# A change to a kernel

A Trainium2 kernel in raw Bass. Each change is traced through the code before it is run; then its result is given, and at the end why.

## The inputs

From the reference program:

~~~python
kernel_name = 'mk_seq_postln_d1_jaxref_r4_981e43'
~~~

The reference program's inputs, by name, type and shape:

~~~text
L0_attn_x: float32 [32, 512, 256]
L0_attn_W_attn: float32 [256, 512]
L0_attn_b_attn: float32 [512]
L0_attn_W_k2: float32 [256, 256]
L0_attn_b_k2: float32 [256]
L0_attn_W_proj: float32 [256, 256]
L0_attn_b_proj: float32 [256]
L0_ffn_router_indices: int32 [512, 2]
L0_ffn_routing_weights: float32 [512, 8]
L0_ffn_gate_up_proj: float32 [8, 256, 512]
L0_ffn_gate_up_proj_bias: float32 [8, 512]
L0_ffn_down_proj: float32 [8, 256, 256]
L0_ffn_down_proj_bias: float32 [8, 256]
~~~

## The kernel

This version passes the check below. Parts that the changes do not touch are left out, as marked.

~~~python
from contextlib import ExitStack
import numpy as np
# ... lines 3 to 8 stand in the diff
ACT = mybir.ActivationFunctionType
P = 128
HEADS, HEAD_DIM = 16, 16
GROUP = 4
GROUPS = HEADS // GROUP
# ... lines 14 to 34 stand in the diff
          (4, 9): ("k2", 0, 4), (5, 9): ("k2", 1, 5)}
N_PIECES = len(PIECES)
RING, KEY_DEPTH, MAX_DEPTH, JUNK = 6, 2, 3, 2
FFN_SLOTS = (3, 4, 5, 7, 8, 9)
def piece_ending(place, slot, ahead, batches):
    if (place, slot) not in PIECES:
        return None
# ... lines 42 to 53 stand in the diff
    assert (tokens, width) == (512, 256) and routed == tokens and inter == width and batches > 1
    end = UNITS * batches
    n_rows = experts * inter2 // P
    last = blocks - 1
    ctx = ExitStack()
    with ctx:
        def sb(name, shape, dt=F32):
            return ctx.enter_context(nc.sbuf_tensor(name, shape, dt))
        def ps(name, cols):
            return ctx.enter_context(nc.psum_tensor(name, [P, cols], F32))
        def sem(name):
            return ctx.enter_context(nc.semaphore(name))
        ident = sb("ident", [P, P])
        wq = sb("wq", [P, halves, 2 * halves, P])
        wk2 = sb("wk2", [P, halves, halves, P])
# ... lines 69 to 97 stand in the diff
        den = sb("den", [P, blocks, GROUP])
        rden = sb("rden", [P, blocks, GROUP])
        stats = sb("stats", [P, blocks, 6])
# ... lines 101 to 103 left out
        rstd = sb("rstd", [P, 5, blocks])
        shift = sb("shift", [P, blocks])
        x1_routed = sb("x1_routed", [P, blocks, width])
        score_t = [ps(f"score_t{i}", 512) for i in range(KEY_DEPTH)]
        score = [ps(f"score{i}", 512) for i in range(MAX_DEPTH)]
        out_t = ps("out_t", 512)
# ... lines 110 to 169 stand in the diff
        EXPERTS_FROM, PER_EXPERT = 10, 6
        n_steps = EXPERTS_FROM + PER_EXPERT * (experts + 1)
        step_times = [SLOTS * u + s for u in range(ffn_first, end) for s in FFN_SLOTS]
# ... lines 173 to 190 left out
        def unit_parts(unit):
            return unit // UNITS, unit % UNITS // GROUPS, unit % GROUPS
# ... lines 193 to 219 left out
        def take_stats(e, m, t, src):
            if t == 0 and m:
                e.wait_ge(s_aggr, m)
            e.bn_stats(stats[:, t, :], src[:, t, :]).then_inc(s_stats, 1)
        def aggregate(e, m):
            e.wait_ge(s_stats, blocks * (m + 1))
            if m:
                e.wait_ge(s_ln, 7 * m)
            for t in range(blocks):
                done = e.bn_aggr(mean_var[:, t, :], stats[:, t, :])
            done.then_inc(s_aggr, 1)
# ... lines 231 to 252 stand in the diff
                b = ahead + 1
                if (place, slot) == (5, 2) and 0 <= b < batches:
                    if b == 0:
                        e.wait_ge(s_const, 2)
                    else:
# ... lines 258 to 266 stand in the diff
                        e.wait_ge(s_apply, blocks)
# ... lines 268 to 294 stand in the diff
                    e.dma_start(out[b].rearrange("(t p) c -> p t c", p=P), resid[:, :, :]).then_inc(s_out, 16)
                if step_at.get(time) == LOADS:
                    e.wait_ge(s_key, SLOTS * last_batch)
                    e.dma_start(chosen_i, router_indices.rearrange("(t p) k -> p t k", p=P)).then_inc(s_fin, 16)
                    e.dma_start(route, routing_weights.rearrange("(t p) k -> p t k", p=P)).then_inc(s_fin, 16)
                    e.dma_start(down_b[0:experts, :], b_down).then_inc(s_fin, 16)
                    e.dma_start(up_b_rows[0:n_rows, :], b_up.rearrange("x (r p) -> (x r) p", p=P)).then_inc(s_fin, 16)
# ... lines 302 to 321 left out
        def _(e):
# ... lines 323 to 337 left out
            for time in times:
                unit, slot = divmod(time, SLOTS)
                place, ahead = unit % UNITS, unit // UNITS
                if 0 <= unit < end and slot % 2:
# ... lines 342 to 344 left out
                    e.wait_ge(s_exp, time + 1)
                    e.affine_select(out=view, in_=view, compare_op=ALU.is_ge, fill=0.0, base=-unit_parts(unit)[1],
                                    pattern=[[0, runs], [0, cut], [1, P]], channel_multiplier=-1).then_inc(s_mask, 1)
                if (place, slot) == (1, 5) and 0 <= ahead - 1 < batches:
                    wide = bass.AP(bias2[:, :].tensor, bias2[:, :].offset, [list(bias2[:, :].ap[0]), [0, blocks], [1, width]])
                    if ahead == 1:
# ... lines 351 to 366 stand in the diff
                    chans = slice(g * GROUP * HEAD_DIM, (g + 1) * GROUP * HEAD_DIM)
                    y = y_sum[b % 2][:, :, chans].rearrange("p t (h d) -> p t h d", d=HEAD_DIM)
                    e.wait_ge(s_normal, done + 1)
                    if a:
                        if g == 0:
                            e.wait_ge(s_value2, GROUPS * (b + 1))
                        e.tensor_tensor(y, y, y_second[g % 2][:, :, :, :], ALU.add).then_inc(s_added, 1)
# ... lines 374 to 399 left out
        def _(e):
            e.preload_act_table_set("natural_log_exp_and_others")
            for time in times:
                unit, slot = divmod(time, SLOTS)
                place, ahead = unit % UNITS, unit // UNITS
                if 0 <= unit < end:
                    pair = time // 2
# ... lines 407 to 414 stand in the diff
                for a, b in ((0, ahead + 1), (1, ahead)):
                    if (place, slot) == ((7, 0), (3, 0))[a] and 0 <= b < batches:
# ... lines 417 to 423 stand in the diff
                    kind, hf, b, n = piece
# ... lines 425 to 461 stand in the diff
                        guess_rstd(e, first_norm(b) + second)
                for second, at in ((0, ((4, 8), (5, 0), (5, 2), (5, 4))), (1, ((6, 8), (7, 0), (7, 2), (7, 4)))):
                    if (place, slot) in at and second <= b < batches:
# ... lines 465 to 490 left out
                if made and made[2] == 1:
                    n = halves * made[0] + made[1]
                    e.wait_ge(s_fsig, n + 1)
                    e.activation(sigm[n % 2], sigm[n % 2], ACT.Ln).then_inc(s_finv, 1)
                    e.wait_ge(s_finv, 2 * n + 1)
                    e.activation(sigm[n % 2], sigm[n % 2], ACT.Exp, scale=-1.0).then_inc(s_finv, 1)
            guess_rstd(e, NORMS - 1)
            for t in range(blocks):
                apply_norm(e, NORMS - 1, t, result, ffn)
# ... lines 500 to 507 stand in the diff
                for h in range(GROUP):
                    n, col = BANK_OF[h, kb]
                    pair = (SLOTS * unit + n) // 2
                    at = n % 2 * 512 + col + first - P * kb
                    if h == 0 or BANK_OF[h, kb][0] // 2 != BANK_OF[h - 1, kb][0] // 2:
                        e.wait_ge(s_mask, pair + 1)
                    done = e.matmul(out_t[32 * h:32 * h + 32, first:first + count], value[:, kb, GROUP * g + h, :],
                                    prob[pair % RING][:, at:at + count], start=start, stop=stop, skip_group_check=True)
                done.then_inc(s_pv, 1)
# ... lines 517 to 553 stand in the diff
                        e.wait_ge(s_value2, GROUPS * b + g + 1)
                    elif g == 0:
                        e.wait_ge(s_value1, b + 1)
                    if unit:
                        e.wait_ge(s_heads, unit)
# ... lines 559 to 564 left out
                    if slot == 2:
                        weigh(unit - 1, 2, 2 * P, 2 * P, stop=True)
                if slot == 5 and 0 <= unit - 1 < end:
                    e.wait_ge(s_heads, unit)
# ... lines 569 to 577 stand in the diff
                for c in range(halves):
                    piece = piece_ending(place, slot + 1 - c, ahead, batches)
# ... lines 580 to 589 stand in the diff
                                e.wait_ge(s_attended, 2 * ahead)
# ... lines 591 to 619 stand in the diff
                    for hf in range(halves):
# ... lines 621 to 627 stand in the diff
                                done = e.transpose(misc[:, t * P:(t + 1) * P], y_sum[b % 2][:, t, hf * P:(hf + 1) * P], ident[:, :])
                            done.then_inc(s_yt_pe, 1)
                    for pair in range(2):
                        for j in range(2):
                            if (place, slot) == (2 + pair, 3 + j):
# ... lines 633 to 639 stand in the diff
                                    done = e.matmul(misc[:, j * width:(j + 1) * width], y_t[:, c, t * P:(t + 1) * P], wp[:, c, :],
                                                    start=(c == 0), stop=(c == halves - 1))
                                if j:
                                    done.then_inc(s_proj, 1)
# ... lines 644 to 689 left out
                if made:
# ... lines 691 to 696 left out
                    if (ex, pair) != (0, 0):
                        e.wait_ge(s_facc, 2 * (2 * ex + pair))
                    for j in range(2):
                        t = 2 * pair + j
                        for c in range(halves):
                            done = e.matmul(banks[DOWN][:, j * width:(j + 1) * width], inner[ex % 2][:, c, t * P:(t + 1) * P],
                                            down_w[ex % 2][:, c, :], start=(c == 0), stop=(c == halves - 1))
# ... lines 704 to 728 stand in the diff
                if 0 <= unit + LEAD < end:
                    b, a, g = unit_parts(unit + LEAD)
                    number = time + SLOTS * LEAD
                    for i, (h, qb, col) in enumerate(MAX_BANKS[slot]):
                        head, n = GROUP * g + h, P * (qb + 1)
                        mask = mask_first[:, :] if a and qb == 0 else mask_rows[a][:, tokens - n:tokens]
                        count = MAX_BEFORE[SLOTS] * (unit + LEAD) + MAX_BEFORE[slot] + i
                        if i == 0:
                            e.wait_ge(s_qry, number + 1)
# ... lines 738 to 769 stand in the diff
                    sums = heads[:, :, :, HEAD_DIM]
                    chans = slice(g * GROUP * HEAD_DIM, (g + 1) * GROUP * HEAD_DIM)
                    y = y_sum[b % 2][:, :, chans].rearrange("p t (h d) -> p t h d", d=HEAD_DIM)
                    wide = bass.AP(rden[:, :, :].tensor, rden[:, :, :].offset,
                                   [list(rden[:, :, :].ap[0]), [GROUP, blocks], [1, GROUP], [0, HEAD_DIM]])
                    e.wait_ge(s_turned, unit)
                    if a:
                        e.tensor_scalar(den[:, :, :], sums, 1e-30, None, ALU.max).then_inc(s_den, 1)
# ... lines 778 to 860 left out
                if made and made[2] == 1:
# ... lines 862 to 865 left out
                        e.wait_ge(s_fdn, 2 * (ex - 1))
                    e.tensor_tensor(inner[ex % 2][:, fb, :], lift[n % 2], sigm[n % 2], ALU.mult).then_inc(s_finner, 1)
            e.wait_ge(s_facc, 4 * experts)
# ... lines 869 to 884 stand in the diff
    args.append(nc.dram_tensor("layer_out", shape, F32, kind="ExternalOutput").ap())
    build_layer(nc, *args)
    result = run_bass_kernel_spmd(nc, [arrays], core_ids=[0])
    return result.results[0]["layer_out"]
~~~

## The check

Each version is built for the chip and then run in the instruction-level simulator with its race detector on. The run must end, and the outputs must be finite and agree with the reference within bounds. A version can fail by a data race, a semaphore race, a deadlock, NaN or inf, wrong values, a read of memory that it has not written, or a refusal by the build. The simulator fills memory that was never written with NaN and refuses most reads of bytes that still belong to an earlier tile.

## Change 1, to the kernel above

~~~diff
--- before.py
+++ after.py
@@ -3,6 +3,7 @@
 import concourse.bass as bass
 from concourse import mybir
 F32 = mybir.dt.float32
+F32R = mybir.dt.float32r
 BF16 = mybir.dt.bfloat16
 I32 = mybir.dt.int32
 ALU = mybir.AluOpType
@@ -14,21 +15,22 @@
 UNITS = 2 * GROUPS
 SLOTS = 10
 LEAD = 5
-PARTS_Q = (0, 0, 1, 0, 2, 1)
-PARTS_K = (0, 1, 0, 2, 0, 1)
+HIGH, LOW = 0, 1
+PARTS_Q = (HIGH, HIGH, LOW)
+PARTS_K = (HIGH, LOW, HIGH)
 TERMS = len(PARTS_Q)
 SCORE_ROWS = TERMS * HEAD_DIM
-MAX_PARTS = 3
+MAX_PARTS = 2
+SIDES, SIDE = 2, 64
 MASKED = -1e30
 LN_EPS = 1e-5
 HUGE = 3e38
-TWO_ONES = np.array([0x3F803F80], np.uint32).view(np.float32).item()
 SWIGLU_ALPHA, LIMIT = 1.702, 7.0
 KEY_BANKS = [[(h, 0, 0)] for h in range(4)] + [[(h, 3, 0), (h, 1, 128)] for h in range(4)] + [
-    [(0, 2, 0), (1, 2, 256)], [(2, 2, 0), (3, 2, 256)]]
+    [(0, 2, 0), (2, 2, 256)], [(1, 2, 0), (3, 2, 256)]]
 BANK_OF = {(h, kb): (n, col) for n, parts in enumerate(KEY_BANKS) for h, kb, col in parts}
-MAX_BANKS = [[(h, 3, 0)] for h in range(4)] + [[(h, 2, 0), (h, 0, 384)] for h in range(4)] + [
-    [(0, 1, 0), (1, 1, 256)], [(2, 1, 0), (3, 1, 256)]]
+MAX_BANKS = [[(h, 3, 0)] for h in (1, 0, 3, 2)] + [[(h, 2, 0), (h, 0, 384)] for h in (1, 0, 3, 2)] + [
+    [(1, 1, 0), (3, 1, 256)], [(0, 1, 0), (2, 1, 256)]]
 MAX_BEFORE = [sum(len(b) for b in MAX_BANKS[:n]) for n in range(SLOTS + 1)]
 TRIANGLES = [(512, 2, 1), (512, 2, 1), (512, 2, 2), (512, 2, 2), (256, 4, 1)]
 PIECES = {(7, 9): ("k", 0, 0), (0, 9): ("q", 0, 1), (1, 9): ("k", 1, 2), (2, 9): ("q", 1, 3),
@@ -42,12 +44,13 @@
     kind, hf, turn = PIECES[place, slot]
     b = ahead + (2 if place == UNITS - 1 else 1)
     return (kind, hf, b, N_PIECES * b + turn) if 0 <= b < batches else None
-def build_layer(nc, x, w_attn, b_attn, w_k2, b_k2, w_proj, b_proj,
+def build_layer(nc, x, x_turned, w_attn, b_qk, w_k2, w_proj, b_proj,
                 router_indices, routing_weights, w_up, b_up, w_down, b_down, out):
     batches, tokens, width = x.shape
     blocks = tokens // P
     halves = width // P
-    heads_half = HEADS // halves
+    pairs = HEADS // SIDES
+    pairs_half = pairs // halves
     experts, _, inter2 = w_up.shape
     inter = inter2 // 2
     routed = router_indices.shape[0]
@@ -69,29 +72,29 @@
         wp = sb("wp", [P, halves, width])
         bias_qk = sb("bias_qk", [P, 3 * halves])
         bias2 = sb("bias2", [P, width])
-        stack_q = [sb(f"stack_q{i}", [P, HEADS, tokens], BF16) for i in range(2)]
-        stack_k = [sb(f"stack_k{i}", [P, HEADS, tokens], BF16) for i in range(2)]
-        stack_k2 = [sb(f"stack_k2{i}", [P, HEADS, tokens], BF16) for i in range(2)]
+        stacks_at = nc.sbuf_base
+        stack_q = [sb(f"stack_q{i}", [P, pairs, tokens], F32R) for i in range(2)]
+        stack_k = [sb(f"stack_k{i}", [P, pairs, tokens], F32R) for i in range(2)]
+        stack_k2 = [sb(f"stack_k2{i}", [P, pairs, tokens], F32R) for i in range(2)]
+        prob_at = nc.sbuf_base
         prob = [sb(f"prob{i}", [P, 1024]) for i in range(RING)]
+        ones = nc.alloc_sbuf_tensor_at("ones", [2 * MAX_PARTS, pairs, tokens], F32R, offset=prob_at)
         value1 = sb("value1", [P, blocks, HEADS, 32])
         value2 = sb("value2", [P, blocks, HEADS, 32])
-        x_in = [sb(f"x_in{i}", [P, blocks, width]) for i in range(2)]
+        x_in = sb("x_in", [P, blocks, width])
         x_next = sb("x_next", [P, blocks, width])
         resid = sb("resid", [P, blocks, width])
         y_sum = [sb(f"y_sum{i}", [P, blocks, width]) for i in range(2)]
         y_second = [sb(f"y_second{i}", [P, blocks, GROUP, HEAD_DIM]) for i in range(2)]
         y_t = sb("y_t", [P, halves, tokens])
-        x_t = sb("x_t", [P, halves, tokens])
+        x_t = [sb(f"x_t{i}", [P, halves, tokens]) for i in range(2)]
         heads_t = sb("heads_t", [P, tokens])
-        part_h = [sb(f"part_h{i}", [P, tokens], BF16) for i in range(2)]
-        part_m = [sb(f"part_m{i}", [P, tokens], BF16) for i in range(2)]
-        part_l = [sb(f"part_l{i}", [P, tokens], BF16) for i in range(2)]
-        part_r = [sb(f"part_r{i}", [P, tokens]) for i in range(2)]
-        max_cols = [sb(f"max_cols{i}", [P, 2, HEADS, blocks]) for i in range(2)]
-        neg_h = sb("neg_h", [64, P], BF16)
-        neg_m = sb("neg_m", [64, P], BF16)
-        neg_l = sb("neg_l", [64, P], BF16)
-        neg_r = sb("neg_r", [64, P])
+        part_f = [sb(f"part_f{i}", [P, tokens]) for i in range(2)]
+        part_h = [sb(f"part_h{i}", [P, tokens], F32R) for i in range(2)]
+        part_l = [sb(f"part_l{i}", [P, tokens], F32R) for i in range(2)]
+        max_cols = [sb(f"max_cols{i}", [P, 2, SIDES, pairs, blocks]) for i in range(2)]
+        neg_h = sb("neg_h", [64, P], F32R)
+        neg_l = sb("neg_l", [64, P], F32R)
         mask_rows = [sb(f"mask_rows{i}", [P, tokens], BF16) for i in range(2)]
         mask_first = sb("mask_first", [P, P], BF16)
         junk = [sb(f"junk{i}", [P, tokens], BF16) for i in range(JUNK)]
@@ -110,60 +113,54 @@
         misc = ps("misc", 512)
         turn = ps("turn", 512)
         s_weights, s_rows, s_next, s_resid, s_out = (sem(f"s_{n}") for n in ("weights", "rows", "next", "resid", "out"))
-        s_x = [sem(f"s_x{i}") for i in range(2)]
+        s_x, s_xt = sem("s_x"), [sem(f"s_xt{i}") for i in range(2)]
         s_stack = {(kind, hf): sem(f"s_stack_{kind}{hf}") for kind in ("q", "k", "k2") for hf in range(halves)}
         s_maxrow = [sem(f"s_maxrow{i}") for i in range(2)]
-        s_const, s_ones, s_sorted, s_bias_t, s_bias = (sem(f"s_{n}") for n in ("const", "ones", "sorted", "bias_t", "bias"))
-        s_key, s_qry, s_pv, s_turned, s_xt_pe, s_piece, s_yt_pe, s_proj, s_neg_pe = (
-            sem(f"s_{n}") for n in ("key", "qry", "pv", "turned", "xt_pe", "piece", "yt_pe", "proj", "neg_pe"))
-        s_exp, s_heads, s_xt, s_high, s_mid, s_yt, s_negh, s_negm, s_rstd, s_apply = (
-            sem(f"s_{n}") for n in ("exp", "heads", "xt", "high", "mid", "yt", "negh", "negm", "rstd", "apply"))
-        s_max, s_rest, s_negr, s_value1, s_den, s_rden, s_normal, s_attended, s_stats, s_aggr = (
-            sem(f"s_{n}") for n in ("max", "rest", "negr", "value1", "den", "rden", "normal", "attended", "stats", "aggr"))
-        s_mask, s_low, s_negl, s_value2, s_added, s_biased, s_ln = (
-            sem(f"s_{n}") for n in ("mask", "low", "negl", "value2", "added", "biased", "ln"))
+        s_const, s_ones, s_bias = (sem(f"s_{n}") for n in ("const", "ones", "bias"))
+        s_key, s_qry, s_pv, s_turned, s_piece, s_yt_pe, s_proj, s_neg_pe = (
+            sem(f"s_{n}") for n in ("key", "qry", "pv", "turned", "piece", "yt_pe", "proj", "neg_pe"))
+        s_exp, s_heads, s_full, s_yt, s_negh, s_rstd, s_apply = (
+            sem(f"s_{n}") for n in ("exp", "heads", "full", "yt", "negh", "rstd", "apply"))
+        s_max, s_negl, s_value1, s_den, s_rden, s_normal, s_attended, s_stats, s_aggr = (
+            sem(f"s_{n}") for n in ("max", "negl", "value1", "den", "rden", "normal", "attended", "stats", "aggr"))
+        s_mask, s_split, s_value2, s_added, s_biased, s_ln = (
+            sem(f"s_{n}") for n in ("mask", "split", "value2", "added", "biased", "ln"))
         s_fin, s_fbias = sem("s_fin"), sem("s_fbias")
         s_fup = [sem(f"s_fup{i}") for i in range(2)]
         s_fdown = [sem(f"s_fdown{i}") for i in range(2)]
         s_fturn, s_fcopy, s_coef, s_fadd, s_fgu, s_fgate, s_flift, s_fexp, s_fsig, s_finv, s_fglu, s_finner, s_fdn, s_facc = (
             sem(f"s_{n}") for n in ("fturn", "fcopy", "coef", "fadd", "fgu", "fgate", "flift", "fexp", "fsig", "finv",
                                     "fglu", "finner", "fdn", "facc"))
-        raw_attn = prob[0][:, :].rearrange("p (h n) -> p h n", h=halves)
-        raw_k2 = prob[1][:, 0:halves * width].rearrange("p (h n) -> p h n", h=halves)
-        raw_bias = prob[2][:, 0:width]
-        bias_rows = prob[3][0:3 * halves, 0:P]
-        bias_sorted = prob[3][0:3 * halves, P:2 * P]
-        WEIGHTS = 6 * 16
+        WEIGHTS = 5 * 16
         spare = batches % 2
         last_batch = UNITS * (batches - 1)
         ffn_first = last_batch + UNITS - LEAD
         banks = [score[i][:, :] for i in range(MAX_DEPTH)]
         GATE, UP, DOWN = range(3)
-        def in_stack(stack, first, shape):
-            n = int(np.prod(shape))
-            flat = stack[spare][:, :, :].rearrange("p h t -> p (h t)")[:, 2 * first:2 * (first + n)].bitcast(F32)
-            names = "abcd"[:len(shape)]
-            sizes = dict(zip(names, shape))
-            return flat.rearrange(f"p ({' '.join(names)}) -> p {' '.join(names)}", **sizes)
+        def over_stack(name, stack, first, shape, dt=F32):
+            at = stacks_at + (2 * stack + spare) * pairs * tokens * 4 + 4 * first
+            return nc.alloc_sbuf_tensor_at(name, [P, *shape], dt, offset=at)[:, :] if len(shape) == 1 else \
+                nc.alloc_sbuf_tensor_at(name, [P, *shape], dt, offset=at)[:, :, :]
+        Q, K, K2 = range(3)
         weight_cols = halves * (inter2 + width)
-        up_w = [in_stack(stack_k, i * weight_cols, (halves, inter2)) for i in range(2)]
-        down_w = [in_stack(stack_k, i * weight_cols + halves * inter2, (halves, width)) for i in range(2)]
-        x1_t = in_stack(stack_k, 2 * weight_cols, (halves, tokens))
-        gate = [in_stack(stack_q, (0 + i) * tokens, (tokens,)) for i in range(2)]
-        sigm = [in_stack(stack_q, (2 + i) * tokens, (tokens,)) for i in range(2)]
-        lift = [in_stack(stack_q, (4 + i) * tokens, (tokens,)) for i in range(2)]
-        ffn = in_stack(stack_q, 6 * tokens, (blocks, width))
-        inner = [in_stack(stack_k2, 2048 + halves * tokens * i, (halves, tokens)) for i in range(2)]
-        down_b = in_stack(stack_k2, 0, (width,))
-        up_b = in_stack(stack_k2, 256, (experts * inter2 // P,))
-        chosen = in_stack(stack_k2, 512, (blocks, 2))
-        same = in_stack(stack_k2, 528, (blocks, 2))
-        route = in_stack(stack_k2, 544, (blocks, experts))
-        coef = in_stack(stack_k2, 576, (blocks, experts))
-        coef_t = in_stack(stack_k2, 1024, (tokens,))
-        up_b_rows = in_stack(stack_k2, 1536, (P,))
-        chosen_i = in_stack(stack_k2, 1664, (blocks, 2)).bitcast(I32)
-        up_b_odd = in_stack(stack_k2, 1792, (n_rows,))
+        up_w = [over_stack(f"up_w{i}", K, i * weight_cols, (halves, inter2)) for i in range(2)]
+        down_w = [over_stack(f"down_w{i}", K, i * weight_cols + halves * inter2, (halves, width)) for i in range(2)]
+        x1_t = over_stack("x1_t", K, 2 * weight_cols, (halves, tokens))
+        gate = [over_stack(f"gate{i}", Q, (0 + i) * tokens, (tokens,)) for i in range(2)]
+        sigm = [over_stack(f"sigm{i}", Q, (2 + i) * tokens, (tokens,)) for i in range(2)]
+        lift = [over_stack(f"lift{i}", Q, (4 + i) * tokens, (tokens,)) for i in range(2)]
+        ffn = over_stack("ffn", Q, 6 * tokens, (blocks, width))
+        inner = [over_stack(f"inner{i}", K2, 2048 + halves * tokens * i, (halves, tokens)) for i in range(2)]
+        down_b = over_stack("down_b", K2, 0, (width,))
+        up_b = over_stack("up_b", K2, 256, (experts * inter2 // P,))
+        chosen = over_stack("chosen", K2, 512, (blocks, 2))
+        same = over_stack("same", K2, 528, (blocks, 2))
+        route = over_stack("route", K2, 544, (blocks, experts))
+        coef = over_stack("coef", K2, 576, (blocks, experts))
+        coef_t = over_stack("coef_t", K2, 1024, (tokens,))
+        up_b_rows = over_stack("up_b_rows", K2, 1536, (P,))
+        chosen_i = over_stack("chosen_i", K2, 1664, (blocks, 2), I32)
+        up_b_odd = over_stack("up_b_odd", K2, 1792, (n_rows,))
         gates_rows = up_b_rows[0:n_rows, :].rearrange("r (c two) -> r two c", two=2)
         result = x1_t.rearrange("p h (t c) -> p (h t) c", c=width)
         LOADS, X1_0, X1_1, UP_BIAS, COEF, DOWN_BIAS = 0, 2, 3, 4, 6, 8
@@ -231,22 +228,21 @@
         block = ctx.enter_context(nc.Block())
         @block.sync
         def _(e):
-            e.dma_start(raw_attn, w_attn.rearrange("(h p) n -> p h n", p=P)).then_inc(s_weights, 16)
-            e.dma_start(raw_k2, w_k2.rearrange("(h p) n -> p h n", p=P)).then_inc(s_weights, 16)
+            e.dma_start(x_t[0][:, :, :], x_turned[0].rearrange("(h p) t -> p h t", p=P)).then_inc(s_xt[0], 16)
+            e.dma_start(wq[:, :, :, :], w_attn.rearrange("(h p) (w n) -> p h w n", p=P, n=P)).then_inc(s_weights, 16)
+            e.dma_start(bias_qk[:, :], b_qk).then_inc(s_weights, 16)
+            e.dma_start(wk2[:, :, :, :], w_k2.rearrange("(h p) (w n) -> p h w n", p=P, n=P)).then_inc(s_weights, 16)
+            R, M = SCORE_ROWS, MAX_PARTS
+            e.wait_ge(s_ones, 2)
+            for side in range(SIDES):
+                for i in range(2):
+                    e.dma_start(stack_k[i][SIDE * side + R:SIDE * side + R + M, :, :].bitcast(F32), ones[0:M, :, :].bitcast(F32)).then_inc(s_rows, 16)
+                    e.dma_start(stack_k2[i][SIDE * side + R + M:SIDE * side + R + 2 * M, :, :].bitcast(F32), ones[0:M, :, :].bitcast(F32)).then_inc(s_rows, 16)
+                    e.dma_start(stack_k2[i][SIDE * side + R:SIDE * side + R + M, :, :].bitcast(F32), ones[M:2 * M, :, :].bitcast(F32)).then_inc(s_rows, 16)
+            e.dma_start(x_t[1][:, :, :], x_turned[1].rearrange("(h p) t -> p h t", p=P)).then_inc(s_xt[1], 16)
+            e.dma_start(x_in[:, :, :], x[0].rearrange("(t p) c -> p t c", p=P)).then_inc(s_x, 16)
             e.dma_start(wp[:, :, :], w_proj.rearrange("(h p) n -> p h n", p=P)).then_inc(s_weights, 16)
-            e.dma_start(raw_bias, b_proj.rearrange("(o n) -> o n", o=1).to_broadcast([P, width])).then_inc(s_weights, 16)
-            e.dma_start(prob[3][0:2 * halves, 0:P], b_attn.rearrange("(r p) -> r p", p=P)).then_inc(s_weights, 16)
-            e.dma_start(prob[3][2 * halves:3 * halves, 0:P], b_k2.rearrange("(r p) -> r p", p=P)).then_inc(s_weights, 16)
-            R, M = SCORE_ROWS, MAX_PARTS
-            ones = stack_k2[0][R + M:R + 2 * M, :, :]
-            e.wait_ge(s_ones, 1)
-            e.dma_start(stack_k[0][R:R + M, :, :], ones).then_inc(s_rows, 16)
-            e.dma_start(stack_k[1][R:R + M, :, :], ones).then_inc(s_rows, 16)
-            e.dma_start(stack_k2[1][R + M:R + 2 * M, :, :], ones).then_inc(s_rows, 16)
-            e.wait_ge(s_ones, 2)
-            e.dma_start(stack_k2[1][R:R + M, :, :], stack_k2[0][R:R + M, :, :]).then_inc(s_rows, 16)
-            for b in range(2):
-                e.dma_start(x_in[b][:, :, :], x[b].rearrange("(t p) c -> p t c", p=P)).then_inc(s_x[b], 16)
+            e.dma_start(bias2[:, :], b_proj.rearrange("(o n) -> o n", o=1).to_broadcast([P, width])).then_inc(s_weights, 16)
             for time in times:
                 unit, slot = divmod(time, SLOTS)
                 place, ahead = unit % UNITS, unit // UNITS
@@ -258,9 +254,13 @@
                         e.wait_ge(s_value2, GROUPS * b)
                     e.dma_start(x_next[:, 0:last, :], x[b, 1:1 + last * P, :].rearrange("(t p) c -> p t c", p=P)).then_inc(s_next, 16)
                     e.dma_start(x_next[0:P - 1, last, :], x[b, 1 + last * P:tokens, :]).then_inc(s_next, 16)
-                    if b + 2 < batches:
+                    if b + 1 < batches:
                         e.wait_ge(s_value1, b + 1)
-                        e.dma_start(x_in[b % 2][:, :, :], x[b + 2].rearrange("(t p) c -> p t c", p=P)).then_inc(s_x[b % 2], 16)
+                        e.dma_start(x_in[:, :, :], x[b + 1].rearrange("(t p) c -> p t c", p=P)).then_inc(s_x, 16)
+                b = ahead + 3
+                if (place, slot) == (6, 0) and 2 <= b < batches:
+                    e.wait_ge(s_piece, N_PIECES * (b - 1))
+                    e.dma_start(x_t[b % 2][:, :, :], x_turned[b].rearrange("(h p) t -> p h t", p=P)).then_inc(s_xt[b % 2], 16)
                 b = ahead - 1
                 if (place, slot) == (1, 0) and 0 <= b < batches:
                     if b == 1:
@@ -268,27 +268,31 @@
                     elif b > 1:
                         e.wait_ge(s_out, 16 * (b - 1))
                     e.dma_start(resid[:, :, :], x[b].rearrange("(t p) c -> p t c", p=P)).then_inc(s_resid, 16)
-                ended = time - 6
+                ended = time - 5
                 piece = piece_ending(ended // SLOTS % UNITS, ended % SLOTS, ended // SLOTS // UNITS, batches)
                 if piece:
                     kind, hf, b, n = piece
                     stack = {"q": stack_q, "k": stack_k, "k2": stack_k2}[kind][b % 2]
-                    parts = part_h[n % 2], part_m[n % 2], part_l[n % 2]
-                    e.wait_ge(s_low, n + 1)
+                    parts = part_h[n % 2], part_l[n % 2]
+                    e.wait_ge(s_split, 2 * n + 2)
                     if b >= 2:
                         reader = UNITS * (b - 2) + (0 if kind == "k" else GROUPS) + (hf + 1) * GROUPS // halves - 1
                         e.wait_ge(s_key, SLOTS * (reader + 1))
                     for term, part in enumerate(PARTS_Q if kind == "q" else PARTS_K):
-                        e.dma_start(stack[term * HEAD_DIM:(term + 1) * HEAD_DIM, hf * heads_half:(hf + 1) * heads_half, :],
-                                    parts[part][:, :]).then_inc(s_stack[kind, hf], 16)
+                        for side in range(SIDES):
+                            row = SIDE * side + term * HEAD_DIM
+                            e.dma_start(stack[row:row + HEAD_DIM, hf * pairs_half:(hf + 1) * pairs_half, :].bitcast(F32),
+                                        parts[part][SIDE * side:SIDE * (side + 1), :].bitcast(F32)).then_inc(s_stack[kind, hf], 16)
                 for a, b in ((0, ahead + 1), (1, ahead)):
                     if (place, slot) == ((7, 2), (3, 2))[a] and 0 <= b < batches:
                         e.wait_ge(s_negl, 2 * b + a + 1)
                         if b >= 2:
                             e.wait_ge(s_key, SLOTS * UNITS * (b - 1))
-                        for part, tile in enumerate((neg_h, neg_m, neg_l)):
-                            row = SCORE_ROWS + MAX_PARTS * a + part
-                            e.dma_start(stack_q[b % 2][row:row + 1, :, :], tile[:, :]).then_inc(s_maxrow[a], 16)
+                        for part, tile in enumerate((neg_h, neg_l)):
+                            for side in range(SIDES):
+                                row = SIDE * side + SCORE_ROWS + MAX_PARTS * a + part
+                                e.dma_start(stack_q[b % 2][row:row + 1, :, :].bitcast(F32),
+                                            tile[32 * side:32 * (side + 1), :].bitcast(F32)).then_inc(s_maxrow[a], 16)
                 b = ahead - 1
                 if (place, slot) == (7, 5) and 1 <= b < batches:
                     e.wait_ge(s_apply, blocks * (first_norm(b) + 2))
@@ -351,16 +355,17 @@
                         e.wait_ge(s_bias, 1)
                     e.wait_ge(s_resid, 16 * ahead)
                     e.tensor_tensor(resid[:, :, :], resid[:, :, :], wide, ALU.add).then_inc(s_biased, 1)
-                ended = time - 5
+                ended = time - 3
                 piece = piece_ending(ended // SLOTS % UNITS, ended % SLOTS, ended // SLOTS // UNITS, batches)
                 if piece:
                     n, i = piece[3], piece[3] % 2
-                    e.wait_ge(s_mid, n + 1)
-                    e.tensor_tensor(part_l[i][:, :], part_r[i][:, :], part_m[i][:, :], ALU.subtract).then_inc(s_low, 1)
-                for a, b in ((0, ahead + 1), (1, ahead)):
-                    if (place, slot) == ((7, 2), (3, 2))[a] and 0 <= b < batches:
-                        e.wait_ge(s_negm, 2 * b + a + 1)
-                        e.tensor_tensor(neg_l[:, :], neg_r[:, :], neg_m[:, :], ALU.subtract).then_inc(s_negl, 1)
+                    e.wait_ge(s_full, n + 1)
+                    if n >= 2:
+                        was, was_hf = [v[:2] for v in PIECES.values() if v[2] == (n - 2) % N_PIECES][0]
+                        e.wait_ge(s_stack[was, was_hf], 16 * TERMS * SIDES * ((n - 2) // N_PIECES + 1))
+                    e.tensor_copy(part_h[i][:, :], part_f[i][:, :]).then_inc(s_split, 1)
+                    e.wait_ge(s_split, 2 * n + 1)
+                    e.tensor_tensor(part_l[i][:, :], part_f[i][:, :], part_h[i][:, :].bitcast(F32), ALU.subtract).then_inc(s_split, 1)
                 done = unit - 2
                 if slot == 0 and 0 <= done < end:
                     b, a, g = unit_parts(done)
@@ -407,8 +412,6 @@
                     if slot % 2 == 0 and pair >= RING:
                         u, k = divmod(pair - RING, SLOTS // 2)
                         e.wait_ge(s_pv, GROUP * u + (1, 1, 3, 3, 4)[k])
-                    if time < RING and slot == 0:
-                        e.wait_ge(s_bias, 1)
                     e.wait_ge(s_key, time + 1)
                     e.activation(prob[pair % RING][:, slot % 2 * 512:slot % 2 * 512 + 512], score_t[time % KEY_DEPTH][:, :], ACT.Exp,
                                  scale=1.0 / np.sqrt(HEAD_DIM).item()).then_inc(s_exp, 1)
@@ -417,7 +420,7 @@
                         m = 2 * b + a
                         e.wait_ge(s_neg_pe, m + 1)
                         if m:
-                            e.wait_ge(s_maxrow[1 - a], 48 * (b + a))
+                            e.wait_ge(s_maxrow[1 - a], 16 * MAX_PARTS * SIDES * (b + a))
                         e.activation(neg_h[:, :], turn[0:64, 0:P], ACT.Copy, scale=-1.0).then_inc(s_negh, 1)
                 piece = piece_ending(place, slot, ahead, batches)
                 if piece:
@@ -425,37 +428,20 @@
                     column = {"q": hf, "k": halves + hf, "k2": 2 * halves + hf}[kind]
                     e.wait_ge(s_piece, n + 1)
                     if n >= 2:
-                        was, was_hf, turn_of = [v for v in PIECES.values() if v[2] == (n - 2) % N_PIECES][0]
-                        e.wait_ge(s_stack[was, was_hf], 16 * TERMS * ((n - 2) // N_PIECES + 1))
-                    e.activation(part_h[n % 2][:, :], misc[:, :], ACT.Identity, bias=bias_qk[:, column:column + 1]).then_inc(s_high, 1)
+                        e.wait_ge(s_split, 2 * (n - 1))
+                    e.activation(part_f[n % 2][:, :], misc[:, :], ACT.Identity, bias=bias_qk[:, column:column + 1]).then_inc(s_full, 1)
                 if slot == 3 and 0 <= unit - 1 < end:
                     e.wait_ge(s_pv, GROUP * unit)
                     if unit >= 2:
                         e.wait_ge(s_turned, unit - 1)
                     e.activation(heads_t[:, :], out_t[:, :], ACT.Copy).then_inc(s_heads, 1)
                 for hf in range(halves):
-                    if (place, slot) == ((7, 3), (7, 6))[hf] and 0 <= ahead + 2 < batches:
-                        b = ahead + 2
-                        e.wait_ge(s_xt_pe, halves * b + hf + 1)
-                        if b:
-                            e.wait_ge(s_piece, N_PIECES * b)
-                        e.activation(x_t[:, hf, :], misc[:, :], ACT.Copy).then_inc(s_xt, 1)
                     if (place, slot) == ((1, 3), (1, 6))[hf] and 0 <= ahead - 1 < batches:
                         b = ahead - 1
                         e.wait_ge(s_yt_pe, halves * b + hf + 1)
                         if b:
                             e.wait_ge(s_proj, 2 * b)
                         e.activation(y_t[:, hf, :], misc[:, :], ACT.Copy).then_inc(s_yt, 1)
-                ended = time - 5
-                piece = piece_ending(ended // SLOTS % UNITS, ended % SLOTS, ended // SLOTS // UNITS, batches)
-                if piece:
-                    n = piece[3]
-                    e.wait_ge(s_rest, n + 1)
-                    e.activation(part_m[n % 2][:, :], part_r[n % 2][:, :], ACT.Copy).then_inc(s_mid, 1)
-                for a, b in ((0, ahead + 1), (1, ahead)):
-                    if (place, slot) == ((7, 2), (3, 2))[a] and 0 <= b < batches:
-                        e.wait_ge(s_negr, 2 * b + a + 1)
-                        e.activation(neg_m[:, :], neg_r[:, :], ACT.Copy).then_inc(s_negm, 1)
                 b = ahead - 1
                 for second, at in ((0, (4, 5)), (1, (6, 5))):
                     if (place, slot) == at and second <= b < batches:
@@ -500,8 +486,6 @@
         @block.tensor
         def _(e):
             e.wait_ge(s_const, 11)
-            e.wait_ge(s_sorted, 1)
-            e.transpose(misc[:, 0:3 * halves], bias_sorted, ident[0:3 * halves, 0:3 * halves]).then_inc(s_bias_t, 1)
             def weigh(unit, kb, first, count, start=False, stop=False):
                 b, a, g = unit_parts(unit)
                 value = value2 if a else value1
@@ -517,37 +501,48 @@
             for time in times:
                 unit, slot = divmod(time, SLOTS)
                 place, ahead = unit % UNITS, unit // UNITS
-                if 0 <= unit < end:
+                here, later = 0 <= unit < end, 0 <= unit + LEAD < end
+                if here:
                     b, a, g = unit_parts(unit)
-                    keys = (stack_k2 if a else stack_k)[b % 2]
-                    rows = SCORE_ROWS + MAX_PARTS * (a + 1)
                     if slot == 0 and g == 0:
                         if unit == 0:
-                            e.wait_ge(s_rows, 64)
-                        e.wait_ge(s_maxrow[a], 48 * (b + 1))
+                            e.wait_ge(s_rows, 12 * 16)
+                        e.wait_ge(s_maxrow[a], 16 * MAX_PARTS * SIDES * (b + 1))
                     if time >= KEY_DEPTH:
                         e.wait_ge(s_exp, time - KEY_DEPTH + 1)
-                    for h, kb, col in KEY_BANKS[slot]:
-                        head, n = GROUP * g + h, tokens - P * kb
-                        done = e.matmul(score_t[time % KEY_DEPTH][:, col:col + n], keys[0:rows, head, kb * P:(kb + 1) * P],
-                                        stack_q[b % 2][0:rows, head, kb * P:tokens], start=True, stop=True)
-                    done.then_inc(s_key, 1)
-                if 0 <= unit + LEAD < end:
+                if later:
                     b, a, g = unit_parts(unit + LEAD)
-                    keys = (stack_k2 if a else stack_k)[b % 2]
                     number = time + SLOTS * LEAD
                     if slot == 0 and g % (GROUPS // halves) == 0:
                         hf = g * halves // GROUPS
-                        e.wait_ge(s_stack["q", hf], 16 * TERMS * (b + 1))
-                        e.wait_ge(s_stack["k2" if a else "k", hf], 16 * TERMS * (b + 1))
+                        e.wait_ge(s_stack["q", hf], 16 * TERMS * SIDES * (b + 1))
+                        e.wait_ge(s_stack["k2" if a else "k", hf], 16 * TERMS * SIDES * (b + 1))
                     if number >= MAX_DEPTH:
                         u, n = divmod(number - MAX_DEPTH, SLOTS)
                         e.wait_ge(s_max, MAX_BEFORE[SLOTS] * u + MAX_BEFORE[n + 1])
-                    for h, qb, col in MAX_BANKS[slot]:
-                        head, n = GROUP * g + h, P * (qb + 1)
-                        done = e.matmul(score[number % MAX_DEPTH][:, col:col + n], stack_q[b % 2][0:SCORE_ROWS, head, qb * P:(qb + 1) * P],
-                                        keys[0:SCORE_ROWS, head, 0:n], start=True, stop=True)
-                    done.then_inc(s_qry, 1)
+                for i in range(2):
+                    if here and i < len(KEY_BANKS[slot]):
+                        b, a, g = unit_parts(unit)
+                        h, kb, col = KEY_BANKS[slot][i]
+                        pair, side = divmod(GROUP * g + h, SIDES)
+                        rows = slice(SIDE * side, SIDE * side + SCORE_ROWS + MAX_PARTS * (a + 1))
+                        keys = (stack_k2 if a else stack_k)[b % 2]
+                        n = tokens - P * kb
+                        done = e.matmul(score_t[time % KEY_DEPTH][:, col:col + n], keys[rows, pair, kb * P:(kb + 1) * P],
+                                        stack_q[b % 2][rows, pair, kb * P:tokens], start=True, stop=True)
+                        if i == len(KEY_BANKS[slot]) - 1:
+                            done.then_inc(s_key, 1)
+                    if later and i < len(MAX_BANKS[slot]):
+                        b, a, g = unit_parts(unit + LEAD)
+                        h, qb, col = MAX_BANKS[slot][i]
+                        pair, side = divmod(GROUP * g + h, SIDES)
+                        rows = slice(SIDE * side, SIDE * side + SCORE_ROWS)
+                        keys = (stack_k2 if a else stack_k)[b % 2]
+                        n = P * (qb + 1)
+                        done = e.matmul(score[number % MAX_DEPTH][:, col:col + n], stack_q[b % 2][rows, pair, qb * P:(qb + 1) * P],
+                                        keys[rows, pair, 0:n], start=True, stop=True)
+                        if i == len(MAX_BANKS[slot]) - 1:
+                            done.then_inc(s_qry, 1)
                 if slot == 6 and 0 <= unit < end:
                     b, a, g = unit_parts(unit)
                     if a:
@@ -569,9 +564,9 @@
                     if unit >= 2:
                         e.wait_ge(s_normal, unit - 1)
                     if place == 0 and ahead < batches:
-                        e.wait_ge(s_negr, 2 * ahead + 1)
+                        e.wait_ge(s_negl, 2 * ahead + 1)
                     if place == 4:
-                        e.wait_ge(s_negr, 2 * ahead + 2)
+                        e.wait_ge(s_negl, 2 * ahead + 2)
                     for t in range(blocks):
                         done = e.transpose(turn[:, t * P:(t + 1) * P], heads_t[:, t * P:(t + 1) * P], ident[:, :])
                     done.then_inc(s_turned, 1)
@@ -580,10 +575,12 @@
                     if piece:
                         kind, hf, b, n = piece
                         if c == 0:
+                            if n == 0:
+                                e.wait_ge(s_weights, WEIGHTS)
                             if n % N_PIECES == 0:
-                                e.wait_ge(s_xt, halves * (b + 1))
+                                e.wait_ge(s_xt[b % 2], 16 * (b // 2 + 1))
                             if n:
-                                e.wait_ge(s_rest, n)
+                                e.wait_ge(s_full, n)
                             if place == 1 and ahead >= 1:
                                 e.wait_ge(s_yt, halves * ahead)
                             if place == 4 and ahead >= 1:
@@ -591,29 +588,15 @@
                             if place == 2 and ahead >= 1:
                                 e.wait_ge(s_attended, 2 * ahead - 1)
                         w = wk2[:, c, hf, :] if kind == "k2" else wq[:, c, hf + (0 if kind == "q" else halves), :]
-                        done = e.matmul(misc[:, :], w, x_t[:, c, :], start=(c == 0), stop=(c == halves - 1))
+                        done = e.matmul(misc[:, :], w, x_t[b % 2][:, c, :], start=(c == 0), stop=(c == halves - 1))
                         if c == halves - 1:
                             done.then_inc(s_piece, 1)
-                for hf in range(halves):
-                    if (place, slot) == ((7, 2), (7, 5))[hf] and 0 <= ahead + 2 < batches:
-                        b = ahead + 2
-                        if hf == 0:
-                            e.wait_ge(s_x[b % 2], 16 * (b // 2 + 1))
-                            if b:
-                                e.wait_ge(s_rest, N_PIECES * b)
-                            else:
-                                e.wait_ge(s_bias, 1)
-                        else:
-                            e.wait_ge(s_xt, halves * b + 1)
-                        for t in range(blocks):
-                            done = e.transpose(misc[:, t * P:(t + 1) * P], x_in[b % 2][:, t, hf * P:(hf + 1) * P], ident[:, :])
-                        done.then_inc(s_xt_pe, 1)
                 for a, b in ((0, ahead + 1), (1, ahead)):
                     if (place, slot) == ((7, 0), (3, 0))[a] and 0 <= b < batches:
                         e.wait_ge(s_max, MAX_BEFORE[SLOTS] * (UNITS * b + GROUPS * (a + 1)))
                         if unit >= 2:
                             e.wait_ge(s_normal, unit - 1)
-                        e.transpose(turn[0:64, 0:P], max_cols[b % 2][:, a, :, :].rearrange("p h q -> p (h q)"),
+                        e.transpose(turn[0:64, 0:P], max_cols[b % 2][:, a, :, :, :].rearrange("p s h q -> p (s h q)"),
                                     ident[:, :]).then_inc(s_neg_pe, 1)
                 b = ahead - 1
                 if 0 <= b < batches:
@@ -621,7 +604,7 @@
                         if (place, slot) == ((1, 2), (1, 5))[hf]:
                             if hf == 0:
                                 e.wait_ge(s_added, GROUPS * (b + 1))
-                                e.wait_ge(s_rest, min(N_PIECES * (b + 2) + 2, N_PIECES * batches))
+                                e.wait_ge(s_full, min(N_PIECES * (b + 2) + 2, N_PIECES * batches))
                             else:
                                 e.wait_ge(s_yt, halves * b + 1)
                             for t in range(blocks):
@@ -633,7 +616,7 @@
                                 t = 2 * pair + j
                                 if j == 0:
                                     e.wait_ge(s_yt, halves * (b + 1))
-                                    e.wait_ge(s_rest, min(N_PIECES * (b + 2) + 3 + pair, N_PIECES * batches))
+                                    e.wait_ge(s_full, min(N_PIECES * (b + 2) + 3 + pair, N_PIECES * batches))
                                     if pair:
                                         e.wait_ge(s_attended, 2 * b + 1)
                                 for c in range(halves):
@@ -704,25 +687,13 @@
                     done.then_inc(s_fdn, 1)
         @block.vector
         def _(e):
-            R = SCORE_ROWS
-            rows = lambda n: stack_k2[0][R:R + n, :, :].rearrange("p h t -> p (h t)").bitcast(F32)
-            e.memset(rows(2 * MAX_PARTS), TWO_ONES).then_inc(s_ones, 1)
+            e.memset(ones[0:2 * MAX_PARTS, :, :], 0.0).then_inc(s_ones, 1)
             e.wait_ge(s_ones, 1)
-            e.memset(rows(MAX_PARTS), 0.0).then_inc(s_ones, 1)
+            e.memset(ones[0:MAX_PARTS, :, :], 1.0).then_inc(s_ones, 1)
             e.wait_ge(s_const, 11)
             e.memset(mask_first[0:1, 0:1], 0.0)
             e.wait_ge(s_weights, WEIGHTS)
-            for piece in range(2 * halves):
-                e.tensor_copy(wq[:, :, piece, :].rearrange("p c (d h) -> p c d h", d=HEAD_DIM),
-                              raw_attn[:, :, piece * P:(piece + 1) * P].rearrange("p c (h d) -> p c d h", d=HEAD_DIM))
-            for hf in range(halves):
-                e.tensor_copy(wk2[:, :, hf, :].rearrange("p c (d h) -> p c d h", d=HEAD_DIM),
-                              raw_k2[:, :, hf * P:(hf + 1) * P].rearrange("p c (h d) -> p c d h", d=HEAD_DIM))
-            e.tensor_tensor(bias2[:, :], raw_bias, raw_bias, ALU.add)
-            e.tensor_copy(bias_sorted.rearrange("r (d h) -> r d h", d=HEAD_DIM),
-                          bias_rows.rearrange("r (h d) -> r d h", d=HEAD_DIM)).then_inc(s_sorted, 1)
-            e.wait_ge(s_bias_t, 1)
-            e.tensor_copy(bias_qk[:, :], misc[:, 0:3 * halves]).then_inc(s_bias, 1)
+            e.tensor_tensor(bias2[:, :], bias2[:, :], bias2[:, :], ALU.add).then_inc(s_bias, 1)
             for time in times:
                 unit, slot = divmod(time, SLOTS)
                 place, ahead = unit % UNITS, unit // UNITS
@@ -738,32 +709,22 @@
                         if count >= JUNK:
                             e.wait_ge(s_max, count - JUNK + 1)
                         e.tensor_tensor_reduce(junk[count % JUNK][:, 0:n], score[number % MAX_DEPTH][:, col:col + n], mask, 1.0, -3e38,
-                                               ALU.add, ALU.max, max_cols[b % 2][:, a, head, qb:qb + 1]).then_inc(s_max, 1)
+                                               ALU.add, ALU.max, max_cols[b % 2][:, a, head % SIDES, head // SIDES, qb:qb + 1]).then_inc(s_max, 1)
                 if (place, slot) == (5, 2) and 0 <= ahead + 1 < batches:
                     b = ahead + 1
-                    e.wait_ge(s_x[b % 2], 16 * (b // 2 + 1))
+                    e.wait_ge(s_x, 16 * (b + 1))
                     if b:
                         e.wait_ge(s_pv, GROUP * (UNITS * (b - 1) + GROUPS))
                     e.tensor_copy(value1[:, :, :, 0:HEAD_DIM],
-                                  x_in[b % 2][:, :, :].rearrange("p t (h d) -> p t h d", d=HEAD_DIM)).then_inc(s_value1, 1)
-                ended = time - 1
-                piece = piece_ending(ended // SLOTS % UNITS, ended % SLOTS, ended // SLOTS // UNITS, batches)
-                if piece:
-                    kind, hf, b, n = piece
-                    column = {"q": hf, "k": halves + hf, "k2": 2 * halves + hf}[kind]
-                    e.wait_ge(s_high, n + 1)
-                    if n >= 2:
-                        e.wait_ge(s_low, n - 1)
-                    e.scalar_tensor_tensor(out=part_r[n % 2][:, :], in0=misc[:, :], scalar=bias_qk[:, column:column + 1],
-                                           in1=part_h[n % 2][:, :], op0=ALU.add, op1=ALU.subtract).then_inc(s_rest, 1)
+                                  x_in[:, :, :].rearrange("p t (h d) -> p t h d", d=HEAD_DIM)).then_inc(s_value1, 1)
                 for a, b in ((0, ahead + 1), (1, ahead)):
                     if (place, slot) == ((7, 1), (3, 1))[a] and 0 <= b < batches:
                         m = 2 * b + a
                         e.wait_ge(s_negh, m + 1)
                         if m:
-                            e.wait_ge(s_negl, m)
-                        e.scalar_tensor_tensor(out=neg_r[:, :], in0=turn[0:64, 0:P], scalar=-1.0, in1=neg_h[:, :],
-                                               op0=ALU.mult, op1=ALU.subtract).then_inc(s_negr, 1)
+                            e.wait_ge(s_maxrow[1 - a], 16 * MAX_PARTS * SIDES * (b + a))
+                        e.scalar_tensor_tensor(out=neg_l[:, :], in0=turn[0:64, 0:P], scalar=-1.0, in1=neg_h[:, :].bitcast(F32),
+                                               op0=ALU.mult, op1=ALU.subtract).then_inc(s_negl, 1)
                 if slot == 6 and 0 <= unit - 1 < end:
                     b, a, g = unit_parts(unit - 1)
                     heads = turn[:, :].rearrange("p (t h w) -> p t h w", t=blocks, h=GROUP)
@@ -869,16 +830,26 @@
             for t in range(blocks):
                 take_stats(e, NORMS - 1, t, ffn)
             aggregate(e, NORMS - 1)
-NAMES = ["L0_attn_x", "L0_attn_W_attn", "L0_attn_b_attn", "L0_attn_W_k2", "L0_attn_b_k2", "L0_attn_W_proj",
+NAMES = ["L0_attn_x", "x_turned", "L0_attn_W_attn", "b_qk", "L0_attn_W_k2", "L0_attn_W_proj",
          "L0_attn_b_proj", "L0_ffn_router_indices", "L0_ffn_routing_weights", "L0_ffn_gate_up_proj",
          "L0_ffn_gate_up_proj_bias", "L0_ffn_down_proj", "L0_ffn_down_proj_bias"]
+def by_side(a):
+    lead, n = a.shape[:-1], a.shape[-1] // (HEADS * HEAD_DIM)
+    a = a.reshape(*lead, n, 2, HEADS // 4, SIDES, HEAD_DIM)
+    return np.moveaxis(a, -3, -1).reshape(*lead, -1)
 def kernel(**inputs):
     import concourse.bacc as bacc
     from concourse.bass_utils import run_bass_kernel_spmd
     nc = bacc.Bacc("TRN2", target_bir_lowering=False, num_devices=1)
+    laid = dict(inputs)
+    laid["x_turned"] = np.swapaxes(np.asarray(inputs["L0_attn_x"]), 1, 2)
+    laid["L0_attn_W_attn"] = by_side(np.asarray(inputs["L0_attn_W_attn"]))
+    laid["L0_attn_W_k2"] = by_side(np.asarray(inputs["L0_attn_W_k2"]))
+    rows = [by_side(np.asarray(inputs[n])).reshape(-1, P) for n in ("L0_attn_b_attn", "L0_attn_b_k2")]
+    laid["b_qk"] = np.concatenate(rows).T
     arrays, args = {}, []
     for name in NAMES:
-        a = np.ascontiguousarray(inputs[name])
+        a = np.ascontiguousarray(laid[name])
         arrays[name] = a
         args.append(nc.dram_tensor(name, a.shape, mybir.dt.from_np(a.dtype), kind="ExternalInput").ap())
     shape = arrays["L0_attn_x"].shape
~~~

### Trace

Step 1. Hunks in order.
- Constants: F32R, PARTS_Q/K of 3 terms, SCORE_ROWS 48, MAX_PARTS 2, SIDES 2, SIDE 64; bank tables regrouped by head parity.
- Signature: `x_turned`, `b_qk` added.
- SBUF: F32R stacks of 8 pairs, `ones` over prob, one `x_in`, two `x_t`, part_f/h/l, neg_h/l, max_cols by side.
- Semaphores: s_xt per buffer, s_full, s_split; s_rest, s_negr, s_negm, s_mid, s_low gone. FFN views become `over_stack` tensors.
- SP: loads, ones rows, x_turned loads, stack and maxrow DMAs.
- Pool: split into high and low; its neg_l subtraction removed.
- ACT: part_f written; x_t copy, part_m and neg_m blocks removed.
- PE: row tiles by side, interleaved key and max matmuls, waits renamed, x transposes removed.
- DVE: ones memsets, bias2, neg_l direct; part_r removed.
- Host: `by_side`, x transpose, b_qk.

Step 2. Host layout. W_attn (256,512) reshapes to (256,2,2,4,2,16); `np.moveaxis(a, -3, -1)` gives n, half, side, dim, pair, so a column within a half is 64*side + 4*dim + pair. The DMA takes 64 partitions into `stack[row:row + HEAD_DIM, hf*4:(hf+1)*4, :]`: dim, then pair. Head = 8*half + 2*pair + side, which matches `divmod(GROUP * g + h, SIDES)`. b_qk is 4+2 rows transposed to [128,6], the shape of bias_qk. The columns agree.

Step 3. Score rows. K rows hold H,L,H against Q rows H,H,L: HH, HL, LH. For a=0 the matmul reads 50 rows, 48 and 49 being maxima times ones. For a=1 it reads 52: k2 rows 48-49 are 0, rows 50-51 are 1. `ones[M:2 * M]` keeps 0.0 and `ones[0:M]` is 1.0, ordered by s_ones. Every row has a writer.

Step 4. Do two row tiles write one PSUM bank together? Key slots 4-7 use one head; slot 8 holds heads 0,2 and slot 9 heads 1,3. Max slot 8 holds 1,3 and slot 9 holds 0,2. Within a slot each bank sees one parity, hence one row tile (0 or 64). Reuse waits on s_exp or s_max. The Trainium skill's PSUM page, which reports errors for different row tiles in one bank and quadrant, is respected.

Step 5. `ones` takes 8*512*4 = 16384 B over prob[0..3]. Could exp overwrite it early? PE waits `s_rows, 12 * 16` (2 sides * 2 * 3 DMAs) before the first key matmul, and exp waits s_key. That replaces the removed s_bias wait. WEIGHTS = 80 counts w_attn, b_qk, w_k2, w_proj and b_proj; PE waits for it at piece 0, ahead of ACT's bias_qk read.

Step 6. x_t: load of b=2 is at (6,0), ahead=-1, after s_piece 6, which is batch 0's six pieces. PE waits s_xt[0] at 32. For b=3: s_piece 12, s_xt[1] at 32. PE reaches (5,9) without needing SP's (6,0), so no cycle. x_in: load b+1 waits s_value1 b+1, and DVE waits 16*(b+1).

Step 7. Pieces. n=0: ACT sets s_full 1, Pool sets s_split 1 then 2, SP waits 2. n=2: ACT waits s_split 2 (part_f[0] free), Pool waits s_stack 16*3*2 = 96 for piece 0 (part_h, part_l free). n=8: (8-2)//6+1 = 2, so 192. Each piece issues 6 DMAs = 96. misc's only piece reader is ACT, and PE waits s_full n. Stack overwrite waits s_key of the last reader. Counts agree.

Step 8. Max rows: 2 parts * 2 sides * 16 = 64, as in `16 * MAX_PARTS * SIDES`. max_cols flattens to side*32 + pair*4 + qb, and `tile[32 * side:32 * (side + 1)]` fits. neg_h and neg_l both wait on the earlier maxrow DMAs. The DVE neg_l has one PSUM input, `turn`, which is legal.

Step 9. Spaces and views. Stacks stay at 16 KiB each; x_in loses 4 KiB and x_t gains 4; parts gain 2 KiB, negs lose 256 B. Growth is small and the complete sum is not printed. K view: 2*1536 + 1024 = 4096 floats, exactly one stack. Whether each engine accepts F32R outputs is not stated by the Trainium skill; nothing printed contradicts it.

Step 10. `turn` after removal of ACT's neg_m. Readers of the max transpose are now ACT at (3,0)/(7,0) and DVE at (3,1)/(7,1): `in0=turn[0:64, 0:P]`. The next PE write is the heads transpose at slot 5 of the same place, 3 or 7 (after unit -1, that of unit 1). What orders it behind DVE? Its waits are s_heads unit, s_normal unit-1, and s_negl only for place 0 or 4. s_normal unit-1 comes from DVE slot 6 of the previous unit, before neg_l. s_heads comes from ACT at slot 3. Before the change ACT at slot 2 waited s_negr for neg_m, so s_heads carried the order. That wait is gone; ACT's slot 3 now implies only its own neg_h read.

Step 11. Another path is s_max. At (7,5) PE's max matmul waits for DVE's maxima of three slots earlier, slot 2, which follow neg_l in DVE's FIFO. That closes place 7: its last case has unit+5 = last_batch+4 < end. For place 3 in earlier batches it also closes. In the last batch at place 3, unit + LEAD = last_batch + 8 = end, so `later` is False and this s_max wait does not exist.

Step 12. Other paths in that last case. Key matmuls wait s_exp; exp waits s_key and s_pv, neither from DVE. Proj at (3,3) waits `s_attended, 2 * b + 1`; in ordinary batches the piece matmul at (2,8) waits the same value before PE can issue (3,0), so that DVE op cannot lie behind neg_l, which needs (3,0). s_full, s_yt and s_mask give nothing visible from DVE. s_maxrow[1], through SP and s_negl, is awaited at place 4 slot 0, too late. FFN steps begin at (3,3); their PE code stands after the slot-5 transposes, and some of it is left out, as are some Pool lines. On the printed lines PE's write of turn[:, 0:128] and DVE's neg_l read of turn[0:64, 0:P] in the last batch have no order. It is also one bank, shared by two engines.

Step 13. The layout, counts and deadlock checks close. The remaining fault is the lost ordering of `turn` at (3,5) of the last batch: DVE is lightly loaded there, so values would probably survive, but a detector of unordered accesses should report it. The forecast is a data race; the residual doubt is an unseen wait that orders it.

Verdict before the run: it fails with a data race (chance of passing: 36 in 100).

### Result

The version was refused by the build.

~~~text
AssertionError: memset: ap has dtype dt.float32r, which MEMSET cannot write (the compiler back end fails NEFF generation with NCC_IXCG864, an ISA check); memset a float32 bitcast of the access pattern instead, ap.bitcast(dt.float32), which fills it with the constant's float32 bits (a float32r matmul truncates the low 12 mantissa bits of whatever the tile holds)
  line 857, in kernel: build_layer(nc, *args)
  line 688, in build_layer: @block.vector
  line 690, in _: e.memset(ones[0:2 * MAX_PARTS, :, :], 0.0).then_inc(s_ones, 1)
~~~

## Trying a fix

The message says that `MEMSET` cannot write `float32r`. Change 1 declares `ones` as `F32R`, and both DVE memsets pass that type through: `e.memset(ones[0:2 * MAX_PARTS, :, :], 0.0)`, where the build stops, and the next one with 1.0. The six row DMAs already use `.bitcast(F32)`, so the memset operands need the same view. It keeps the bytes and the tensor's type; 0.0 and 1.0 have clear low mantissa bits, so truncation loses nothing. No other printed memset writes an F32R tile. The race of steps 10 to 12 is separate: in the last batch at (3,5), PE rewrites `turn` with nothing printed to order it after DVE's `neg_l` read. The existing wait for `s_negl` at `2 * ahead + 2` has to hold at place 3 too.

~~~diff
--- before.py
+++ after.py
@@ -566,5 +566,5 @@
                     if place == 0 and ahead < batches:
                         e.wait_ge(s_negl, 2 * ahead + 1)
-                    if place == 4:
+                    if place in (3, 4):
                         e.wait_ge(s_negl, 2 * ahead + 2)
                     for t in range(blocks):
@@ -688,7 +688,7 @@
         @block.vector
         def _(e):
-            e.memset(ones[0:2 * MAX_PARTS, :, :], 0.0).then_inc(s_ones, 1)
+            e.memset(ones[0:2 * MAX_PARTS, :, :].bitcast(F32), 0.0).then_inc(s_ones, 1)
             e.wait_ge(s_ones, 1)
-            e.memset(ones[0:MAX_PARTS, :, :], 1.0).then_inc(s_ones, 1)
+            e.memset(ones[0:MAX_PARTS, :, :].bitcast(F32), 1.0).then_inc(s_ones, 1)
             e.wait_ge(s_const, 11)
             e.memset(mask_first[0:1, 0:1], 0.0)
~~~

Both memsets now write float32 views of the same bytes, so the refusal goes. At (3,5) the count `2 * ahead + 2` is reached by DVE's (3,1) subtraction, whose inputs come from PE at (3,0) and ACT at (3,2). None needs the slot-5 transposes, so no cycle arises. No space is added. The remaining risk is another refusal of an F32R operand, a space total, or a race in the lines that are left out. Chance of passing: 77 in 100.

The patched version passed the check.

The run confirms that the memsets were the refusal and that the patched version passes; it was not run on a chip. The patch cures that fault and keeps the change whole. No run tested the `s_negl` hunk alone, so the race stays unproven. The "six row DMAs" are three lines issuing 12. "ACT at (3,2)" is false: ACT writes `neg_h` at (3,0), and DVE also waits for `s_maxrow`.

## Why change 1 failed

The rule that decides the case comes from the build: an instruction's output dtype must be one that its opcode can write, and MEMSET takes float32 but not float32r. Before the change the `rows` lambda ended in `.bitcast(F32)` over a bf16 stack, and no printed tile was declared float32r; change 1 is what defines `F32R`. The passing version still writes `part_h`, `part_l`, `neg_h` and `neg_l` as F32R, so the build does not refuse that dtype on those outputs.

On a chip. The build refuses this version, so no program exists and nothing reaches a chip.

The trace in hindsight. Step 9 went wrong. It took "nothing printed contradicts it" as enough for F32R outputs, without going through the instructions one by one. Steps 3 and 5 handled `ones` only for values and ordering. The diff gave a sign: the removed `rows` lambda filled through `.bitcast(F32)`, and the DMAs that touch F32R tiles are bitcast too, while the two new memsets are not. That sign raises the question; the MEMSET rule itself had to be known.

Steps 10 and 11 hold. Step 12 has one weak reason: that the FFN code "stands after the slot-5 transposes" holds only within one pass of the time loop. The FFN steps at (3,3) and (3,4) run in earlier passes than (3,5), so a wait in their left-out lines could still order the write. The patched version waits for `s_negl` at place 3, which orders the write whatever those lines hold. Step 13 went from that race to its verdict without setting a build refusal ahead of it.

To carry over. When a change gives a tile the dtype float32r, check each instruction that writes it by opcode, memsets first, since MEMSET cannot write that dtype. A bitcast that the new fill lost against the old one is a place to look.
